# Extra TensorE matmuls before the two expert phases, gated on the row-scatter semaphores

A Trainium2 kernel in raw Bass, reviewed for correctness before it was run.

## The reference

~~~python
import numpy as np
import jax
import jax.numpy as jnp
def _softmax(x, axis=-1):
    return jax.nn.softmax(x, axis=axis)
def _gelu(x):
    return jax.nn.gelu(x, approximate=True)
def _silu(x):
    return jax.nn.silu(x)
def _sigmoid(x):
    return jax.nn.sigmoid(x)
def _layernorm(x, axis=-1, eps=1e-05):
    m = jnp.mean(x, axis=axis, keepdims=True)
    v = jnp.var(x, axis=axis, keepdims=True)
    return (x - m) / jnp.sqrt(v + eps)
def _scatter_add(tgt, idx, src, axis=0):
    return tgt.at[idx].add(src)
def _segment_sum(src, seg, n):
    return jax.ops.segment_sum(src, seg, n)
kernel_name = 'mk_early_fusion_d2_tok_img1024_r4_c97f48'
def setup_inputs(seed: int=0):
    np.random.seed(seed)
    _w = jnp.asarray
    def _rec_inputs():
        import jax
        import jax.numpy as jnp
        _rk = jax.random.key(seed)
        x = 7.22013e-05 + 1.00017 * jax.random.normal(jax.random.fold_in(_rk, 1), (4, 1, 512, 256), jnp.float32)
        txt = 1.55315e-05 + 0.0209517 * jax.random.normal(jax.random.fold_in(_rk, 2), (4, 77, 256), jnp.float32)
        return (x, txt)
    x, txt = _rec_inputs()
    def _L0_tok_setup():
        import jax, jax.numpy as jnp
        import numpy as np
        import math
        EMBED_DIM = 256
        NUM_HEADS = 16
        HEAD_DIM = EMBED_DIM // NUM_HEADS
        INPUT_DIM = 256
        key = jax.random.key(seed)
        k_x, k_wqkv, k_wout = jax.random.split(key, 3)
        x = jax.random.normal(k_x, (4, 1, 512, INPUT_DIM), dtype=jnp.float32)
        def xavier(k, shape):
            fan_out, fan_in = shape
            bound = math.sqrt(6.0 / (fan_in + fan_out))
            return jax.random.uniform(k, shape, jnp.float32, -bound, bound)
        w_qkv = xavier(k_wqkv, (3 * EMBED_DIM, INPUT_DIM))
        b_qkv = jnp.zeros((3 * EMBED_DIM,), jnp.float32)
        w_out = xavier(k_wout, (EMBED_DIM, EMBED_DIM))
        b_out = jnp.zeros((EMBED_DIM,), jnp.float32)
        return {'x': x, 'w_qkv': w_qkv, 'b_qkv': b_qkv, 'w_out': w_out, 'b_out': b_out}
    _L0_tok_all = _L0_tok_setup()
    _L0_tok_in = {k: v for k, v in _L0_tok_all.items() if k in ('w_qkv', 'b_qkv', 'w_out', 'b_out')}
    del _L0_tok_all
    def _L0_attn_setup():
        import jax, jax.numpy as jnp
        import numpy as np
        import math
        D_MODEL = 256
        D_STATE = 16
        DT_RANK = 64
        BATCH = 4
        SEQLEN = 512
        key = jax.random.key(seed)
        ks = jax.random.split(key, 4)
        u = jax.random.normal(ks[0], (BATCH, SEQLEN, D_MODEL), dtype=jnp.float32)
        A = jnp.tile(jnp.arange(1, D_STATE + 1, dtype=jnp.float32)[None, :], (D_MODEL, 1))
        A_log = jnp.log(A)
        D_skip = jnp.ones((D_MODEL,), dtype=jnp.float32)
        dt_init_std = DT_RANK ** (-0.5)
        dt_proj_w = jax.random.uniform(ks[1], (D_MODEL, DT_RANK), dtype=jnp.float32, minval=-dt_init_std, maxval=dt_init_std)
        dt_proj_b = jnp.zeros((D_MODEL,), dtype=jnp.float32)
        x_proj_w = jax.random.normal(ks[2], (DT_RANK + 2 * D_STATE, D_MODEL), dtype=jnp.float32) * D_MODEL ** (-0.5)
        return {'u': u, 'A_log': A_log, 'D_skip': D_skip, 'dt_proj_w': dt_proj_w, 'dt_proj_b': dt_proj_b, 'x_proj_w': x_proj_w}
    _L0_attn_all = _L0_attn_setup()
    _L0_attn_in = {k: v for k, v in _L0_attn_all.items() if k in ('A_log', 'D_skip', 'dt_proj_w', 'dt_proj_b', 'x_proj_w')}
    del _L0_attn_all
    def _L0_ffn_setup():
        import jax, jax.numpy as jnp
        import numpy as np
        B, S, D, E, F = (2, 512, 256, 14, 512)
        key = jax.random.key(seed)
        k = jax.random.split(key, 4)
        h = jax.random.normal(k[0], (B, S, D), dtype=jnp.float32)
        router_w = jax.random.normal(k[1], (D, E), dtype=jnp.float32) * 0.02
        w1 = jax.random.uniform(k[2], (E, D, F), dtype=jnp.float32, minval=-1.0, maxval=1.0) * float(np.sqrt(6.0 / D))
        w2 = jax.random.uniform(k[3], (E, F, D), dtype=jnp.float32, minval=-1.0, maxval=1.0) * float(np.sqrt(6.0 / F))
        b1 = jnp.zeros((E, F), dtype=jnp.float32)
        b2 = jnp.zeros((E, D), dtype=jnp.float32)
        return {'h': h, 'router_w': router_w, 'w1': w1, 'b1': b1, 'w2': w2, 'b2': b2}
    _L0_ffn_all = _L0_ffn_setup()
    _L0_ffn_in = {k: v for k, v in _L0_ffn_all.items() if k in ('router_w', 'w1', 'b1', 'w2', 'b2')}
    del _L0_ffn_all
    def _L1_attn_setup():
        import jax, jax.numpy as jnp
        import numpy as np
        D = 256
        key = jax.random.key(seed)
        ks = jax.random.split(key, 7)
        s = 1.0 / np.sqrt(D)
        X = jax.random.normal(ks[0], (4, 512, D), dtype=jnp.float32)
        Wq = jax.random.uniform(ks[1], (D, D), jnp.float32, -s, s)
        Wk = jax.random.uniform(ks[2], (D, D), jnp.float32, -s, s)
        Wv = jax.random.uniform(ks[3], (D, D), jnp.float32, -s, s)
        bq = jax.random.uniform(ks[4], (D,), jnp.float32, -s, s)
        bk = jax.random.uniform(ks[5], (D,), jnp.float32, -s, s)
        bv = jax.random.uniform(ks[6], (D,), jnp.float32, -s, s)
        return {'X': X, 'Wq': Wq, 'bq': bq, 'Wk': Wk, 'bk': bk, 'Wv': Wv, 'bv': bv}
    _L1_attn_all = _L1_attn_setup()
    _L1_attn_in = {k: v for k, v in _L1_attn_all.items() if k in ('Wq', 'bq', 'Wk', 'bk', 'Wv', 'bv')}
    del _L1_attn_all
    def _L1_ffn_setup():
        import jax, jax.numpy as jnp
        import numpy as np
        E = 128
        D = 256
        C = 64
        key = jax.random.key(seed)
        kx, kg, ke = jax.random.split(key, 3)
        x = jax.random.normal(kx, (4, 512, D), dtype=jnp.float32)
        wg = jax.random.normal(kg, (D, E), dtype=jnp.float32) * 0.02
        we = jax.random.normal(ke, (E, D, D), dtype=jnp.float32) * 0.02
        return {'x': x, 'wg': wg, 'we': we}
    _L1_ffn_all = _L1_ffn_setup()
    _L1_ffn_in = {k: v for k, v in _L1_ffn_all.items() if k in ('wg', 'we')}
    del _L1_ffn_all
    return {'x': x, 'txt': txt, 'L0_tok_w_qkv': _L0_tok_in['w_qkv'], 'L0_tok_b_qkv': _L0_tok_in['b_qkv'], 'L0_tok_w_out': _L0_tok_in['w_out'], 'L0_tok_b_out': _L0_tok_in['b_out'], 'L0_attn_A_log': _L0_attn_in['A_log'], 'L0_attn_D_skip': _L0_attn_in['D_skip'], 'L0_attn_dt_proj_w': _L0_attn_in['dt_proj_w'], 'L0_attn_dt_proj_b': _L0_attn_in['dt_proj_b'], 'L0_attn_x_proj_w': _L0_attn_in['x_proj_w'], 'L0_ffn_router_w': _L0_ffn_in['router_w'], 'L0_ffn_w1': _L0_ffn_in['w1'], 'L0_ffn_b1': _L0_ffn_in['b1'], 'L0_ffn_w2': _L0_ffn_in['w2'], 'L0_ffn_b2': _L0_ffn_in['b2'], 'L1_attn_Wq': _L1_attn_in['Wq'], 'L1_attn_bq': _L1_attn_in['bq'], 'L1_attn_Wk': _L1_attn_in['Wk'], 'L1_attn_bk': _L1_attn_in['bk'], 'L1_attn_Wv': _L1_attn_in['Wv'], 'L1_attn_bv': _L1_attn_in['bv'], 'L1_ffn_wg': _L1_ffn_in['wg'], 'L1_ffn_we': _L1_ffn_in['we']}
def reference(x, txt, L0_tok_w_qkv, L0_tok_b_qkv, L0_tok_w_out, L0_tok_b_out, L0_attn_A_log, L0_attn_D_skip, L0_attn_dt_proj_w, L0_attn_dt_proj_b, L0_attn_x_proj_w, L0_ffn_router_w, L0_ffn_w1, L0_ffn_b1, L0_ffn_w2, L0_ffn_b2, L1_attn_Wq, L1_attn_bq, L1_attn_Wk, L1_attn_bk, L1_attn_Wv, L1_attn_bv, L1_ffn_wg, L1_ffn_we):
    import jax
    import jax.numpy as jnp
    def _L0_tok_ref(x, w_qkv, b_qkv, w_out, b_out):
        import jax, jax.numpy as jnp
        import numpy as np
        import math
        EMBED_DIM = 256
        NUM_HEADS = 16
        HEAD_DIM = EMBED_DIM // NUM_HEADS
        INPUT_DIM = 256
        B, y, S, _ = x.shape
        qkv = jnp.einsum('bysd,ed->byse', x, w_qkv) + b_qkv
        qkv = qkv.reshape(B, S, NUM_HEADS, 3 * HEAD_DIM).transpose(0, 2, 1, 3)
        q, k, v = jnp.split(qkv, 3, axis=-1)
        logits = jnp.einsum('bhqd,bhkd->bhqk', q, k) / math.sqrt(HEAD_DIM)
        attn = jax.nn.softmax(logits, axis=-1)
        vals = jnp.einsum('bhqk,bhkd->bhqd', attn, v)
        vals = vals.transpose(0, 2, 1, 3).reshape(B, S, EMBED_DIM)
        return jnp.einsum('bse,oe->bso', vals, w_out) + b_out
    def _L0_attn_ref(u, A_log, D_skip, dt_proj_w, dt_proj_b, x_proj_w):
        import jax, jax.numpy as jnp
        import numpy as np
        import math
        D_MODEL = 256
        D_STATE = 16
        DT_RANK = 64
        BATCH = 4
        SEQLEN = 512
        xp = jnp.einsum('bld,kd->blk', u, x_proj_w)
        dlow = xp[..., :DT_RANK]
        Bm = xp[..., DT_RANK:DT_RANK + D_STATE]
        Cm = xp[..., DT_RANK + D_STATE:]
        delta = jax.nn.softplus(jnp.einsum('blr,dr->bld', dlow, dt_proj_w) + dt_proj_b)
        A = -jnp.exp(A_log)
        def step(h, xs):
            dt, b_t, c_t, u_t = xs
            dA = jnp.exp(dt[..., None] * A)
            dB = dt[..., None] * b_t[:, None, :]
            h = dA * h + dB * u_t[..., None]
            y_t = jnp.sum(h * c_t[:, None, :], axis=-1)
            return (h, y_t)
        h0 = jnp.zeros((u.shape[0], D_MODEL, D_STATE), dtype=u.dtype)
        xs = (jnp.moveaxis(delta, 1, 0), jnp.moveaxis(Bm, 1, 0), jnp.moveaxis(Cm, 1, 0), jnp.moveaxis(u, 1, 0))
        _, ys = jax.lax.scan(step, h0, xs)
        y = jnp.moveaxis(ys, 0, 1)
        return y + u * D_skip[None, None, :]
    def _L0_ffn_ref(h, router_w, w1, b1, w2, b2):
        import jax, jax.numpy as jnp
        import numpy as np
        B, S, D, E, F = (2, 512, 256, 14, 512)
        Bb, Ss, Dd = h.shape
        x = h.reshape(-1, Dd)
        logits = x @ router_w
        assignments = jnp.argmax(logits, axis=-1)
        probs = jax.nn.softmax(logits, axis=-1)
        weights = jnp.take_along_axis(probs, assignments[:, None], axis=1)[:, 0]
        hid = jnp.einsum('nd,edf->nef', x, w1) + b1
        hid = jax.nn.gelu(hid, approximate=False)
        all_out = jnp.einsum('nef,efd->ned', hid, w2) + b2
        sel = jnp.take_along_axis(all_out, assignments[:, None, None], axis=1)[:, 0, :]
        moe_out = (sel * weights[:, None]).reshape(Bb, Ss, Dd)
        return moe_out
    def _L1_attn_ref(X, Wq, bq, Wk, bk, Wv, bv):
        import jax, jax.numpy as jnp
        import numpy as np
        D = 256
        N, S, Dm = X.shape
        scale = jnp.asarray(Dm ** 0.5, X.dtype)
        Q = jnp.einsum('nsd,ed->nse', X, Wq) + bq
        K = jnp.einsum('nsd,ed->nse', X, Wk) + bk
        V = jnp.einsum('nsd,ed->nse', X, Wv) + bv
        scores = jnp.einsum('nqd,nkd->nqk', Q, K) / scale
        causal = jnp.triu(jnp.ones((S, S), dtype=bool), k=1)
        scores = jnp.where(causal, -jnp.inf, scores)
        weights = jax.nn.softmax(scores, axis=-1)
        return jnp.einsum('nqk,nkd->nqd', weights, V)
    def _L1_ffn_ref(x, wg, we):
        import jax, jax.numpy as jnp
        import numpy as np
        E = 128
        D = 256
        C = 64
        B, S, d = x.shape
        xt = x.reshape(-1, d)
        T = xt.shape[0]
        logits = xt @ wg
        gates = jax.nn.softmax(logits, axis=-1)
        e1 = jnp.argmax(gates, axis=-1)
        mask1 = jax.nn.one_hot(e1, E, dtype=logits.dtype)
        logits2 = jnp.where(mask1 > 0, -jnp.inf, logits)
        e2 = jnp.argmax(logits2, axis=-1)
        mask2 = jax.nn.one_hot(e2, E, dtype=logits.dtype)
        g1 = jnp.take_along_axis(gates, e1[:, None], 1)[:, 0]
        g2 = jnp.take_along_axis(gates, e2[:, None], 1)[:, 0]
        denom = jnp.maximum(g1 + g2, jnp.finfo(gates.dtype).eps)
        g1, g2 = (g1 / denom, g2 / denom)
        loc1 = jnp.take_along_axis(jnp.cumsum(mask1, axis=0), e1[:, None], 1)[:, 0].astype(jnp.int32) - 1
        counts1 = mask1.sum(axis=0)
        loc2 = (jnp.take_along_axis(jnp.cumsum(mask2, axis=0), e2[:, None], 1)[:, 0] + counts1[e2]).astype(jnp.int32) - 1
        v1 = (loc1 < C).astype(xt.dtype)
        v2 = (loc2 < C).astype(xt.dtype)
        idx1 = e1.astype(jnp.int32) * C + jnp.minimum(loc1, C - 1)
        idx2 = e2.astype(jnp.int32) * C + jnp.minimum(loc2, C - 1)
        buf = jnp.zeros((E * C, d), dtype=xt.dtype)
        buf = buf.at[idx1].add(xt * v1[:, None])
        buf = buf.at[idx2].add(xt * v2[:, None])
        yb = jnp.einsum('ecd,edf->ecf', buf.reshape(E, C, d), we).reshape(E * C, d)
        y = (g1 * v1)[:, None] * yb[idx1] + (g2 * v2)[:, None] * yb[idx2]
        return y.reshape(B, S, d)
    h = _L0_tok_ref(x, L0_tok_w_qkv, L0_tok_b_qkv, L0_tok_w_out, L0_tok_b_out)
    h = jnp.concatenate([h, txt], axis=1)
    h = h + _L0_attn_ref(_layernorm(h, axis=-1), L0_attn_A_log, L0_attn_D_skip, L0_attn_dt_proj_w, L0_attn_dt_proj_b, L0_attn_x_proj_w)
    h = h + _L0_ffn_ref(_layernorm(h, axis=-1), L0_ffn_router_w, L0_ffn_w1, L0_ffn_b1, L0_ffn_w2, L0_ffn_b2)
    h = h + _L1_attn_ref(_layernorm(h, axis=-1), L1_attn_Wq, L1_attn_bq, L1_attn_Wk, L1_attn_bk, L1_attn_Wv, L1_attn_bv)
    h = h + _L1_ffn_ref(_layernorm(h, axis=-1), L1_ffn_wg, L1_ffn_we)
    return h
_drawn_inputs = setup_inputs
def setup_inputs(seed=0):
    import zlib
    import numpy as np
    out = dict(_drawn_inputs(seed))
    spreads = {'L0_tok_b_qkv': (0.0, 0.1),
     'L0_tok_b_out': (0.0, 0.1),
     'L0_attn_D_skip': (1.0, 0.2),
     'L0_attn_dt_proj_b': (0.0, 0.1),
     'L0_ffn_b1': (0.0, 0.8),
     'L0_ffn_b2': (0.0, 0.8)}
    factors = {'L1_attn_Wq': 8.0,
     'L1_attn_bq': 26.742,
     'L1_attn_Wk': 8.0,
     'L1_attn_bk': 64.0,
     'L1_attn_bv': 7.518,
     'L1_ffn_we': 2.726}
    for name, (base, spread) in spreads.items():
        noise = np.random.default_rng([zlib.crc32(name.encode()), seed]).standard_normal(out[name].shape)
        drawn = base * np.exp(spread * noise) if base else spread * noise
        out[name] = jnp.asarray(drawn.astype(out[name].dtype))
    for name, factor in factors.items():
        out[name] = (out[name] * factor).astype(out[name].dtype)
    return out
~~~

## The kernel before

This version passed the check below.

Parts that the change does not touch are left out, as marked.

~~~python
import concourse.bass as bass
from concourse import mybir
from contextlib import ExitStack
def fusion_kernel(nc, A, out):
    F32, BF16, FP16, U32 = mybir.dt.float32, mybir.dt.bfloat16, mybir.dt.float16, mybir.dt.uint32
    ALU, ACT, AX = mybir.AluOpType, mybir.ActivationFunctionType, mybir.AxisListType
    P = 128
    NB, S, D = 4, 512, 256
    TXT = 77
    L = S + TXT
    LP = L + 1
    KC = D // P
    QT = S // P
    NT = QT + 1
    H, HD = 16, D // 16
    HG = H // 4
    HR = 32
    NU = HG * QT
    SLOTS = 4
    NS = 16
    RANK = 64
    EPS = 1e-5
    LT = NT * P
    NE2, CAP = 128, 64
    NP2 = NE2 // 2
    FT = 3
    FIN = 2 * FT + 1
    RING, LOAD = 32, 8
    PLACES, XG, YG = RING // LOAD + 2, 4, 3
    NGR = NE2 // LOAD
    GP = LOAD // 2
    DW = D + 1
    NOWHERE = 1 << 20
    TG = 4
    FEPS = 1.1920928955078125e-07
    NE1, FF = 14, 512
    FC = FF // P
    MT = (NB * L + NE1 * (P - 1)) // P
    XB = 4
    NF = NT * (NB - 1)
    PAIRS = [(t, min(t + 2, NF)) for t in range(0, NF, 2)] + [(t, t + 1) for t in range(NF, NB * NT)]
    NPF = (NF + 1) // 2
    ctx = ExitStack()
    with ctx:
        def sb(name, shape, dt=F32):
            return ctx.enter_context(nc.sbuf_tensor(name, shape, dt))
        def sem(name):
            return ctx.enter_context(nc.semaphore(name))
        def dram(name, shape, dt=F32):
            return nc.dram_tensor(name, shape, dt).ap()
        ps = ctx.enter_context(nc.psum_tensor("ps", [P, 8, 512], F32))
# ... lines 52 to 56 left out
        G = NB * NT
        GG = G // TG
# ... lines 59 to 66 left out
        def eb(name, shape, dt=F32):
            return early.enter_context(nc.sbuf_tensor(name, shape, dt))
# ... lines 69 to 80 left out
        OT = eb("OT", [P, HG, S])
# ... lines 82 to 114 left out
        def lb(name, shape, dt=F32):
            return late.enter_context(nc.sbuf_tensor(name, shape, dt))
        yg_place3 = ExitStack()
        yg = yg_place3.enter_context(nc.sbuf_tensor("yg", [P, G, D], F32))
# ... lines 119 to 122 left out
        tri = lb("tri", [P, P], BF16)
        onesm = lb("onesm", [P, P], BF16)
        real = lb("real", [P, G])
        iota1 = lb("iota1", [P, NE1])
# ... lines 127 to 132 left out
        first = lb("first", [P, G])
        hot = lb("hot", [P, G, NE1], BF16)
        cntA = lb("cntA", [P, NE1, NF])
        cumA = lb("cumA", [P, NE1, NF])
# ... lines 137 to 171 left out
        def tb(name, shape, dt=F32):
            return last.enter_context(nc.sbuf_tensor(name, shape, dt))
        yg_place = ExitStack()
        yg5 = yg_place.enter_context(nc.sbuf_tensor("yg5", [P, NB, 2, NT, D], F32))
        yg_place.close()
        ring = tb("ring", [P, RING, KC, D])
        wg = tb("wg", [P, KC, NE2])
        tri5 = tb("tri5", [P, 3, P], BF16)
        nottoken5 = tb("nottoken5", [P, G])
        home5 = tb("home5", [P, G + 1])
# ... lines 182 to 192 left out
        diag5 = diag_place.enter_context(nc.sbuf_tensor("diag5", [P, NB, NT - FT, 2, P], F32))
        diag_place.close()
        hot5 = tb("hot5", [P, G, 2, NE2], BF16)
        hsum = tb("hsum", [P, 2, 2, NE2], BF16)
        junk = tb("junk", [P, NT, 3, NE2])
# ... lines 198 to 211 left out
        def qb(name, shape, dt=F32):
            return turn4.enter_context(nc.sbuf_tensor(name, shape, dt))
# ... lines 214 to 312 left out
        act_ex = sem("act_ex")
        rows_out = sem("rows_out")
        tile_in = [sem(f"tile_in{v}") for v in range(XB)]
        pe_xg = sem("pe_xg")
# ... lines 317 to 359 left out
        pe_rank5 = sem("pe_rank5")
        dve_rank5 = sem("dve_rank5")
        c5 = sem("c5")
        dve_ex5 = sem("dve_ex5")
        dve_to5 = sem("dve_to5")
        rows5_out = [sem("rows5_out0"), sem("rows5_out1")]
        dve_dest5 = sem("dve_dest5")
        dve_dest = sem("dve_dest")
# ... lines 368 to 373 left out
        N_CONSTS = 11
        N_LAST = 5
        N_W4 = 4
        N_LATE = 10
# ... lines 378 to 391 left out
        SETS = ((0, 1), (2, 3), (5, 6))
        QG = HG - 1
        THIRD = 22
        TILES_AT = {7: 0, 8: 1, 10: 2, 11: 3, 13: 4}
        ADDS_AT = {9: 0, 12: 1, 14: 2}
        Y_ROUNDS = ((0, 2), (2, 4), (4, 5))
        def gap_bank(hg, which):
            return 5 + (2 * hg + which) % 3
        def q_bank(b, hg, which):
            if b == 0:
                return 4 if hg else which
            if b == 1:
                return 7
            return gap_bank(hg, which) if hg < QG else (4, 3)[which]
        def v_bank(b):
            return 7 if b == 1 else 4
        def turn_bank(b):
            return 7 if b < 2 else 4
        def score_set(b, v):
            if b != 1:
                return SETS[v % 3]
            if v < 2 * QT:
                return (5, 6)
            return ((5, 6), (3, 4))[v % 2] if v < THIRD else ((0, 1), (3, 4), (5, 6))[v % 3]
        def score_banks(b, v):
            lo, hi = score_set(b, v)
            return slice(lo, hi + 1)
        def freed_by(b, v):
            before = [n for n in range(max(0, v - 4), v) if score_set(b, n) == score_set(b, v)]
            return 2 * NU * b + before[-1] + 1 if before else None
        def turned_set(b, v):
            return SETS[v % 2] if b == 0 and v >= NU else SETS[v % 3]
        def turned_banks(b, v):
            lo, hi = turned_set(b, v)
            return slice(lo, hi + 1)
        def turned_free(b, v):
            before = [n for n in range(max(0, v - 3), v) if turned_set(b, n) == turned_set(b, v)]
            return 2 * NU * b + before[-1] + 1 if before else None
        def last_maxima(b, v):
            return max(n for n in range(2 * NU) if score_set(b, n) == turned_set(b, v)) + 1
        def y_bank(b):
            return 1 if b == NB - 2 else 7
        def rows_of(i):
            return P if i < QT else LP - S
        ROWS_AT = {1: (0,), 2: (1,), 3: (2,), 4: (3,), 6: (4,), 10: (5,), 11: (6, 7)}
        Y_AT = (4, 5, 6)
        CHOICE = 14
        def turned_state(q):
            return ps[:, 3 + q % 2, :]
        def scaled_state(q):
            return bc[:, q % SLOTS, 1, 0:S]
        V_HOME = ((5, 0), (5, 1), (6, 0), (7, 0), (7, 1))
        V_FIRST, V_REST = range(0, 3), range(3, NT)
        CHOICE_BANK = (3, 2, 7)
        TALLY_BANK = 7
        DIAG_AT = 3
        def rank_banks(part):
            return (3, 4) if part else (0, 1)
        def y_count(b, r):
            return len(Y_ROUNDS) * b + r + 1
        def units_ahead(n):
            return range(min(NU, 16 * n // 9), min(NU, 16 * (n + 1) // 9))
        def pieces(lo, hi):
            cuts = [lo] + [x for x in (S, 2 * S) if lo < x < hi] + [hi]
            return list(zip(cuts[:-1], cuts[1:]))
        A = {n: a.bitcast(BF16) if n in ("tri", "onesm", "tri5") else a for n, a in A.items()}
        block = ctx.enter_context(nc.Block())
        @block.sync
        def _(q):
            q.dma_start(xT[:, :, :], A["xT"][0]).then_inc(x_in, 16)
            q.dma_start(wqk[:, 0], A["wqk"][:, 0]).then_inc(wq_in, 16)
            q.dma_start(bqk[:, :, :], A["bqk"]).then_inc(bqk_in, 16)
            q.dma_start(wqk[:, 1:HG], A["wqk"][:, 1:HG]).then_inc(wq_rest_in, 16)
            q.dma_start(ident[:, :], A["ident"]).then_inc(consts_in, 16)
            q.dma_start(wv[:, :, :], A["wvT"]).then_inc(consts_in, 16)
            q.dma_start(wo[:, :, :], A["woT"]).then_inc(consts_in, 16)
            q.dma_start(bvb[:, :, :], A["bvb"]).then_inc(consts_in, 16)
            q.dma_start(bo[:, :], bias_rows("bo")).then_inc(consts_in, 16)
            q.dma_start(xpw[:, :, :], A["xpwT"]).then_inc(consts_in, 16)
            q.dma_start(dtw[:, :], A["dtwT"]).then_inc(consts_in, 16)
            q.dma_start(dtb[:, :], A["dtb"]).then_inc(consts_in, 16)
            q.dma_start(dskd[:, :, :], A["dskd"]).then_inc(consts_in, 16)
            q.dma_start(alog[:, :], A["alog"]).then_inc(consts_in, 16)
            q.dma_start(dsk[:, :], A["dsk"]).then_inc(consts_in, 16)
            q.wait_ge(pool_init, 2)
            for b in range(NB):
                q.dma_start(Hs[0:TXT, b * NT + QT, :], A["txt"][b]).then_inc(txt_in, 16)
            def load_x(b):
                q.wait_ge(pe_v, 2 * b)
                q.wait_ge(pe_q, 2 * HG * b)
                q.dma_start(xT[:, :, :], A["xT"][b]).then_inc(x_in, 16)
            def spread(b, n):
                k = NS * b + n
                if k >= SLOTS:
                    q.wait_ge(dve_dBu, k - SLOTS + 1)
                    q.wait_ge(dve_hC, min(k - SLOTS + 1, NS * (NB - 1)))
                if b == NB - 1:
                    q.dma_start(bc[:, k % SLOTS, 0, :],
                                bc_dram[b, 2 * n:2 * n + 1].to_broadcast([P, LP])).then_inc(bc_in[k % SLOTS], 16)
                    return
                q.dma_start(bc[:, k % SLOTS, :, :].rearrange("p w t -> p (w t)"),
                            bc_dram[b, 2 * n:2 * n + 2].rearrange("(o w) t -> o (w t)", o=1).to_broadcast([P, 2 * LP])).then_inc(bc_in[k % SLOTS], 16)
            load_x(1)
            q.dma_start(xs_dram.rearrange("(j p) d -> p j d", p=P),
                        zeros[:, :].rearrange("p (o d) -> p o d", o=1).to_broadcast([P, MT, DW])).then_inc(zero_out, 16)
            q.dma_start(ys_dram.rearrange("(j p) d -> p j d", p=P),
                        zeros[:, 0:D].rearrange("p (o d) -> p o d", o=1).to_broadcast([P, G, D])).then_inc(zero_out, 16)
# ... lines 499 to 502 left out
            for b in range(NB):
# ... lines 504 to 512 left out
                if b == NB - 1:
                    q.wait_ge(dve_h1, 2 * NB)
                    for dst, name in ((rw[:, :, :], "rw"), (tri[:, :], "tri"), (onesm[:, :], "onesm"), (real[:, :], "real"),
                                      (iota1[:, :], "iota1"), (iota128[:, :], "iota128"), (ramp[:, :], "ramp"),
                                      (keep[:, :], "keep1"), (nottoken[:, :], "nottoken")):
# ... lines 518 to 537 left out
            first_weights(1)
            q.wait_ge(rows_out, 16 * G)
            q.wait_ge(zero_out, 64)
            def tile_load(j, v, first):
# ... lines 542 to 551 left out
            for v in range(XB):
                tile_load(v, v, True)
                if v % 2:
                    for w in range(v + 1, min(v + 3, XB)):
# ... lines 556 to 567 left out
            for b in range(NB):
                q.dma_start(yg[:, NT * b:NT * (b + 1), :],
                            ys_dram.rearrange("(p n) d -> p n d", p=P)[:, NT * b:NT * (b + 1), :]).then_inc(yg_in[b], 16)
            for dst, name in ((wg[:, :, :], "wg"), (tri5[:, :, :], "tri5"), (home5[:, :], "home5"), (nottoken5[:, :], "nottoken"),
                              (iota5[:, :], "iota5")):
                q.dma_start(dst, A[name]).then_inc(last_in, 16)
# ... lines 574 to 582 left out
            q.wait_ge(zero_out, 64)
            q.wait_ge(rows5_out[0], 16 * G)
            q.wait_ge(rows5_out[1], 16 * G)
            def group_load(g):
                q.dma_start(xg5[:, g % XG, :, :],
# ... lines 588 to 610 left out
        def _(pe):
# ... lines 612 to 664 left out
            def scores(b, u, g):
# ... lines 666 to 682 left out
                for hh in (2 * g, 2 * g + 1):
                    m = nc.tensor.matmul(ps[:, banks.start + hh % 2, :], Qh[HR * hh:HR * (hh + 1), hg, P * i:P * (i + 1)],
                                         Kh[HR * hh:HR * (hh + 1), hg, :], start=True, stop=True)
                m.then_inc(pe_s, 1)
            def unit_scores(b, u):
# ... lines 688 to 718 left out
            def project_dt_part(b, room, c):
                pe.wait_ge(act_xp, b + 1)
                for lo, hi in pieces(c * LP, (c + 1) * LP):
                    m = nc.tensor.matmul(room[:, lo:hi], dtw[:, P * c:P * (c + 1)], xpo[0:RANK, lo - c * LP:hi - c * LP], start=True, stop=True)
                if c == KC - 1:
                    m.then_inc(pe_dt, 1)
# ... lines 725 to 727 left out
            def skip(b):
                for i in range(NT):
                    for c in range(KC):
                        nc.tensor.matmul(tail[0:rows_of(i), D * i + P * c:D * i + P * (c + 1)], uT[:, c, P * i:P * i + rows_of(i)], dskd[:, c, :],
                                         start=(i % 2 == 0 and c == 0), stop=False, skip_group_check=True)
            def turn_gates(b):
                pe.wait_ge(act_ut, b + 1)
# ... lines 735 to 756 left out
            def tscores(b, n):
# ... lines 758 to 762 left out
                for g in range(2):
# ... lines 764 to 769 left out
                    for hh in (2 * g, 2 * g + 1):
                        m = nc.tensor.matmul(ps[:, banks.start + hh % 2, :], Kh[HR * hh:HR * (hh + 1), hg, P * j:P * (j + 1)],
                                             Qh[HR * hh:HR * (hh + 1), hg, :], start=True, stop=True)
                    m.then_inc(pe_st, 1)
            def weighted(b, n):
# ... lines 775 to 801 left out
            def add_scaled(q):
# ... lines 803 to 805 left out
                nc.tensor.matmul(tail[0:rows, D * first:D * last], ident[0:rows, 0:rows], scaled_state(q)[0:rows, 0:D * (last - first)],
                                 start=False, stop=(q >= len(Y_ROUNDS) * (NS - 1)), skip_group_check=True).then_inc(pe_gs, 1)
            def turn_heads(b, hgs):
                for hg in hgs:
# ... lines 810 to 828 left out
            def turn_both_tile(b, i):
# ... lines 830 to 846 left out
                for c in range(KC):
                    at = D * (i - first) + P * c
                    dst = ps[0:rows, y_bank(b), at:at + P]
                    nc.tensor.matmul(dst, yS[:, c, tokens], ident[:, :], start=True, stop=False)
                    m = nc.tensor.matmul(dst, yodd[:, c, tokens], ident[:, :], start=False, stop=True)
                if i == last - 1:
                    m.then_inc(pe_yt, 1)
# ... lines 854 to 990 left out
            def route_rank(part):
                tiles = slice(NF, G) if part else slice(0, NF)
                width = NE1 * (tiles.stop - tiles.start)
                pe.wait_ge(dve_hot, part + 1)
                if part:
                    pe.wait_ge(dve_slots, 1)
                chosen = hot[:, tiles, :].rearrange("p g e -> p (g e)")
                earlier, all_rows = rank_banks(part)
                nc.tensor.matmul(ps[:, earlier, 0:width], tri[:, :], chosen, start=True, stop=True)
                nc.tensor.matmul(ps[:, all_rows, 0:width], onesm[:, :], chosen, start=True, stop=True).then_inc(pe_rank, 1)
            def one_expert():
                for p in range(NPF, len(PAIRS)):
                    route_turn(p)
                for p in range(NPF, len(PAIRS)):
                    route_logits(p)
                route_rank(1)
                pe.wait_ge(dve_te, 1)
                pe.wait_ge(w_in, 16 * NE1 + 16)
                def turn(j, v, first):
                    pe.wait_ge(tile_in[v], 2 * XB * (j - v) + 32)
                    if not first:
                        pe.wait_ge(act_xg, j - 1)
                    for c in range(KC):
                        m = nc.tensor.transpose(ps[:, v % 2, P * c:P * (c + 1)], xg[:, v, P * c:P * (c + 1)], ident[:, :])
                    m.then_inc(pe_xg, 1)
                def expert(j):
                    return pe.value_load(tei[0:1, bass.ds(j, 1)], min_val=0, max_val=NE1 - 1)
                def up(j, v, first):
                    u = v % 2
                    pe.wait_ge(act_xg, j + 1)
                    if not first:
                        pe.wait_ge(act_gelu, j - 1)
                    for f in range(FC):
                        for c in range(KC):
                            m = nc.tensor.matmul(ps[:, 2 + u, P * f:P * (f + 1)], W1[:, v, c, P * f:P * (f + 1)], xgT[:, u, c, :],
                                                 start=(c == 0), stop=(c == KC - 1))
                    m.then_inc(pe_up, 1)
                def down(j, u, first):
                    e = expert(j)
                    pe.wait_ge(act_gelu, j + 1)
                    if not first:
                        pe.wait_ge(dve_yo, j - 1)
                    for f in range(FC):
                        m = nc.tensor.matmul(ps[:, 6 + u, 0:D], hidT[:, u, f, :], W2[:, e, f, :], start=(f == 0), stop=(f == FC - 1))
                    m.then_inc(pe_down, 1)
                def step(j, v, first, left=2):
                    if left > 0:
                        up(j + 1, (v + 1) % XB, first and v < 1)
                    if left > 1:
                        turn(j + 2, (v + 2) % XB, False)
                    down(j, v % 2, first and v < 2)
                turn(0, 0, True)
                up(0, 0, True)
                turn(1, 1, True)
                for v in range(XB):
                    step(v, v, True)
                with pe.Fori(1, (MT - 2) // XB) as i:
                    for v in range(XB):
                        step(XB * i + v, v, False, 2)
                for j in range((MT - 2) // XB * XB, MT):
                    step(j, j % XB, False, MT - 1 - j)
            def turn_row(t, bank):
                pe.wait_ge(act_xa5, t + 1)
                for c in range(KC):
                    m = nc.tensor.transpose(ps[:, bank, P * c:P * (c + 1)], xa5[:, t, P * c:P * (c + 1)], ident[:, :])
                m.then_inc(pe_xaT5, 1)
            def logits(t, bank):
                pe.wait_ge(act_xaT5, t + 1)
                for c in range(KC):
                    m = nc.tensor.matmul(ps[:, bank, D:D + NE2], xaT5[:, t % 2, c, :], wg[:, c, :], start=(c == 0), stop=(c == KC - 1))
                m.then_inc(pe_lg5, 1)
            def rank(b, banks, part):
                pe.wait_ge(dve_hot5, b + 1)
                if b:
                    pe.wait_ge(act_hsum, b)
                def pair(t):
                    return hot5[:, NT * b + t, :, :].rearrange("p k e -> p (k e)")
                def earlier():
                    return hsum[:, (b - 1) % 2, :, :].rearrange("p k e -> p (k e)")
                for t in range(2 * part, min(2 * part + 2, NT)):
                    dst = ps[:, banks[part], D * (t % 2):D * (t % 2 + 1)]
                    m = nc.tensor.matmul(dst, tri5[:, 0, :], pair(t), start=True, stop=(b == 0 and t == 0))
                    for before in range(t):
                        m = nc.tensor.matmul(dst, tri5[:, 1, :], pair(before), start=False, stop=(b == 0 and before == t - 1))
                    if b:
                        m = nc.tensor.matmul(dst, tri5[:, 1, :], earlier(), start=False, stop=True)
                if part == 2:
                    taken = ps[:, banks[part], D:D + NE2]
                    for t in range(NT):
                        m = nc.tensor.matmul(taken, tri5[:, 1, :], hot5[:, NT * b + t, 0, :], start=(t == 0), stop=(b == 0 and t == NT - 1))
                    if b:
                        m = nc.tensor.matmul(taken, tri5[:, 1, :], hsum[:, (b - 1) % 2, 0, :], start=False, stop=True)
                m.then_inc(pe_rank5, 1)
            def tally(b, bank):
                pe.wait_ge(dve_hot5, b + 1)
                dst = ps[:, bank, 0:D]
                for t in range(NT):
                    m = nc.tensor.matmul(dst, tri5[:, 2, :], hot5[:, NT * b + t, :, :].rearrange("p k e -> p (k e)"),
                                         start=(t == 0), stop=(b == 0 and t == NT - 1))
                if b:
                    m = nc.tensor.matmul(dst, tri5[:, 2, :], hsum[:, (b - 1) % 2, :, :].rearrange("p k e -> p (k e)"),
                                         start=False, stop=True)
                m.then_inc(pe_rank5, 1)
            def causal():
# ... lines 1095 to 1125 left out
                def attend(b):
# ... lines 1127 to 1136 left out
                    def row_turn(i):
                        if i in (1, 2):
                            pe.wait_ge(dve_lg5, NT * (b - 1) + i)
                        if i == 3 and b >= 2:
                            pe.wait_ge(dve_rank5, 3 * (b - 2) + 1)
                        if i == QT:
                            pe.wait_ge(dve_lg5, NT * (b - 1) + QT)
# ... lines 1144 to 1152 left out
                    for i in range(NT):
# ... lines 1154 to 1169 left out
                        elif i == NT - 1 and not last:
                            if b >= 2:
                                pe.wait_ge(dve_rank5, 3 * (b - 2) + 2)
                            turned(b + 1)
                        if b and i:
# ... lines 1175 to 1191 left out
                        if b >= 2 and i == QT:
                            pe.wait_ge(dve_rank5, 3 * (b - 1))
                            tally(b - 2, TALLY_BANK)
                pe.wait_ge(w4_in, 16 * N_W4)
                turned(0)
                project(0)
                for b in range(NB):
                    attend(b)
                    if b + 1 < NB:
                        project(b + 1)
            def two_experts():
                b = NB - 1
                logits(NT * b - 1, 3)
                pe.wait_ge(dve_h4, G)
                homes = (0, 2, 4, 6, 0)
                for i in range(NT):
                    if i == QT:
                        pe.wait_ge(dve_lg5, NT * b + 1)
                    turn_row(NT * b + i, homes[i])
                    if i:
                        logits(NT * b + i - 1, homes[i - 1])
                    if 1 <= i <= 3:
                        rank(b - 1, (1, 5, 7), i - 1)
                    if i == 3:
                        pe.wait_ge(dve_lg5, NT * b)
                        tally(b - 1, 3)
                logits(G - 1, homes[NT - 1])
                rank(b, (3, 1, 5), 0)
                pe.wait_ge(dve_rank5, 3 * (b - 1) + 1)
                rank(b, (3, 1, 5), 1)
                pe.wait_ge(dve_rank5, 3 * (b - 1) + 2)
                rank(b, (3, 1, 5), 2)
                def turn(j):
                    g, m = j // GP, j % GP
                    if m == 0:
                        pe.wait_ge(tile_in[g % XG], tile5_loads(g % XG, g // XG + 1))
                    if j >= 2:
                        pe.wait_ge(act_xg5, j - 1)
                    for c in range(KC):
                        t = nc.tensor.transpose(ps[:, j % 2, P * c:P * (c + 1)], xg5[:, g % XG, m, P * c:P * (c + 1)], ident[:, :])
                    t.then_inc(pe_xg5, 1)
                def multiply(j):
                    g, m = j // GP, j % GP
                    if m == 0:
                        pe.wait_ge(ring_in[g % PLACES], 16 * (g // PLACES + 1))
                    pe.wait_ge(act_xg5, j + 1)
                    if j >= 4:
                        pe.wait_ge(dve_y5, j - 3)
                    for c in range(KC):
                        for k in range(2):
                            t = nc.tensor.matmul(ps[CAP * k:CAP * (k + 1), 2 + j % 4, 0:D], xgT5[:, j % 2, c, CAP * k:CAP * (k + 1)],
                                                 weights_of(g % PLACES)[:, 2 * m + k, c, :], start=(c == 0), stop=(c == KC - 1))
                    t.then_inc(pe_y5, 1)
                turn(0)
                for j in range(NP2):
                    if j + 1 < NP2:
                        turn(j + 1)
                    multiply(j)
                pe.wait_ge(dve_diag5, NB)
                for b in range(NB):
                    pe.wait_ge(yg_in[b], 16 + 16)
                    if b >= 2:
                        pe.wait_ge(dve_h5, FIN * (b - 1))
                    for i in range(FT, NT):
                        at = D * (i - FT)
                        for k in range(2):
                            t = nc.tensor.matmul(ps[:, 6 + b % 2, at:at + D], diag5[:, b, i - FT, k, :], yg5[:, b, k, i, :],
                                                 start=(k == 0), stop=(k == 1))
                    t.then_inc(pe_y5, 1)
            first_front()
            first_back()
            first_chain()
            back_ahead(1, 0)
            for b in range(1, NB - 1):
                front(b + 1, b)
                back_ahead(b + 1, b)
            last_scan()
            one_expert()
            causal()
            two_experts()
        @block.scalar
        def _(act):
            def take_q(b, hg, which):
                bank = q_bank(b, hg, which)
                act.wait_ge(pe_q, 2 * (HG * b + hg) + which + 1)
                nc.scalar.activation((Kh if which else Qh)[:, hg, :], ps[:, bank, :], ACT.Identity, bias=bqk[:, hg, which:which + 1]).then_inc(act_q, 1)
            def take_v(b, half):
                act.wait_ge(pe_v, 2 * b + half + 1)
                nc.scalar.activation(Vh[:, 2 * half:2 * half + 2, :, 0:HD].rearrange("p i h d -> p (i h) d"),
                                     ps[:, v_bank(b), :].rearrange("p (h d) -> p h d", d=HD), ACT.Copy).then_inc(act_v, 1)
            def standard_deviations(b):
                act.wait_ge(dve_stats, b + 1)
                nc.scalar.activation(rstd[:, :], mv[:, :, 1], ACT.Ln).then_inc(act_std, 1)
                act.wait_ge(act_std, 2 * b + 1)
                nc.scalar.activation(rstd[:, :], rstd[:, :], ACT.Exp, scale=-0.5).then_inc(act_std, 1)
            def normalise(b):
                act.wait_ge(dve_rstd, b + 1)
                for i in range(NT):
                    v = nc.scalar.activation(xn[:, i, :], Hs[:, b * NT + i, :], ACT.Identity, bias=nbias[:, i:i + 1], scale=rstd[:, i:i + 1])
                v.then_inc(act_xn, 1)
            def take_u(b, room):
                act.wait_ge(pe_ut, b + 1)
                nc.scalar.activation(uT[:, :, :], room[:, 0:KC * LT].rearrange("p (c t) -> p c t", c=KC)[:, :, 0:LP], ACT.Copy).then_inc(act_ut, 1)
            def take_x(b, room):
# ... lines 1296 to 1465 left out
            def one_expert():
# ... lines 1467 to 1485 left out
                act.wait_ge(dve_te, 1)
                turned(0, 0, True)
                turned(1, 1, True)
                gelu(0, 0, True)
                turned(2, 0, False)
                gelu(1, 1, True)
                turned(3, 1, False)
                with act.Fori(1, (MT - 2) // 2) as i:
# ... lines 1494 to 1615 left out
        def _(pool):
# ... lines 1617 to 1644 left out
            for part, tiles in enumerate((range(NF), range(NF, G))):
                pool.wait_ge(act_xa, len(PAIRS) if part else NPF)
                pool.wait_ge(dve_slots, part + 1)
                for t in tiles:
                    nc.gpsimd.indirect_dma_start(xs_dram, bass.IndirectOffsetOnAxis(slots[:, t:t + 1], 0), xa[:, t, :], None,
                                                 bounds_check=MT * P - 1, oob_is_err=False).then_inc(rows_out, 16)
            def result(j, v):
                pool.wait_ge(dve_yo, j + 1)
# ... lines 1653 to 1663 left out
            def scatter(t, k):
                nc.gpsimd.indirect_dma_start(xs5_dram, bass.IndirectOffsetOnAxis(to5[:, k, t:t + 1], 0), xa5[:, t, :], None,
                                             bounds_check=NE2 * CAP - 1, oob_is_err=False).then_inc(rows5_out[k], 16)
            nc.gpsimd.tensor_copy(xa5[:, :, D:DW].rearrange("p g o -> p (g o)"), home5[:, 0:G]).then_inc(pool_home5, 1)
            pool.wait_ge(pool_home5, 1)
            for b in range(NB):
                pool.wait_ge(act_xa5, NT * (b + 1))
                if b:
                    pool.wait_ge(rows5_out[1], 16 * NT * b)
                for i in range(NT):
                    if i % 2 == 0:
# ... lines 1675 to 1686 left out
        def _(dve):
            def maxima(b, u, g):
# ... lines 1689 to 1692 left out
                nc.vector.tensor_reduce(slots32(mxn[:, hg % 2, i, :])[:, 2 * g:2 * g + 2, HD], ps[:, score_banks(b, 2 * u + g), :], AX.X, ALU.max,
                                        negate=True).then_inc(dve_max, 1)
            def minus(b, hg):
                dve.wait_ge(pe_mt, HG * b + hg + 1)
# ... lines 1697 to 1892 left out
            def route_choice(part):
# ... lines 1894 to 1906 left out
                link3(nc.vector.tensor_tensor(first[:, tiles], first[:, tiles], nottoken[:, tiles], ALU.add))
                nc.vector.tensor_tensor(hot[:, tiles, :], order, per_tile(first), ALU.is_equal).then_inc(dve_hot, 1)
                nc.vector.tensor_tensor(lg[:, tiles, :], lg[:, tiles, :], per_tile(slotf), ALU.subtract).then_inc(dve_ex, 1)
            def place(tiles, cum, part):
# ... lines 1911 to 1914 left out
            def store_places(tiles):
                dve.wait_ge(dve_ex, 2 if tiles.start else 1)
                link3(nc.vector.tensor_tensor(pos[:, tiles, :], pos[:, tiles, :], hot[:, tiles, :], ALU.mult))
                link3(nc.vector.tensor_reduce(slotf[:, tiles], pos[:, tiles, :], AX.X, ALU.add))
                nc.vector.tensor_tensor(slots[:, tiles], slotf[:, tiles], nottoken[:, tiles], ALU.add).then_inc(dve_slots, 1)
# ... lines 1920 to 1988 left out
            def one_expert():
# ... lines 1990 to 2010 left out
                for v in range(XB):
                    result(v, v, True)
                with dve.Fori(1, MT // XB) as i:
                    for v in range(XB):
# ... lines 2015 to 2059 left out
            def hots(b):
# ... lines 2061 to 2068 left out
                link5(nc.vector.tensor_tensor(bm5[:, :, :], i85[:, :, 0:2],
                                              nottoken5[:, tiles].rearrange("p (m o) -> p m o", o=1).to_broadcast([P, NT, 2]), ALU.add))
                nc.vector.tensor_tensor(hot5[:, tiles, :, :].rearrange("p m k e -> p (m k) e"),
                                        iota5[:, :].rearrange("p (o e) -> p o e", o=1).to_broadcast(many),
                                        bm5[:, :, :].rearrange("p m (k o) -> p (m k) o", o=1).to_broadcast(many),
                                        ALU.is_equal).then_inc(dve_hot5, 1)
            def first_rows(b, banks, part):
# ... lines 2076 to 2080 left out
                for t in tiles:
                    for k in range(2):
                        ins = nc.vector.tensor_tensor_reduce(out=junk[:, t, k, :], in0=hot5[:, NT * b + t, k, :],
                                                             in1=ps[:, banks[part], D * (t % 2) + NE2 * k:D * (t % 2) + NE2 * (k + 1)],
                                                             scale=1.0, scalar=0.0, op0=ALU.mult, op1=ALU.add,
                                                             accum_out=loc[:, NT * b + t, k:k + 1])
                if part == 2:
                    if b == NB - 1:
                        nc.vector.tensor_copy(c1[:, :], ps[:, banks[part], D:D + NE2])
                    second_counts(b, ps[:, banks[part], D:D + NE2]).then_inc(dve_rank5, 1)
                else:
                    ins.then_inc(dve_rank5, 1)
                dve.wait_ge(dve_rank5, 3 * b + part + 1)
                nc.vector.tensor_scalar(over5[:, own], loc[:, span, 0], float(CAP - 1), float(NOWHERE), ALU.is_gt, ALU.mult)
                link5(nc.vector.scalar_tensor_tensor(out=row5[:, own], in0=bm5[:, own, 0], scalar=float(CAP), in1=loc[:, span, 0],
                                                     op0=ALU.mult, op1=ALU.add))
                nc.vector.tensor_tensor(to5[:, 0, span], over5[:, own], row5[:, own], ALU.add).then_inc(dve_to5, 1)
            def second_counts(b, taken):
                for t in range(NT):
                    ins = nc.vector.tensor_tensor_reduce(out=junk[:, t, 2, :], in0=hot5[:, NT * b + t, 1, :], in1=taken,
                                                         scale=1.0, scalar=0.0, op0=ALU.mult, op1=ALU.add,
                                                         accum_out=add5[:, NT * b + t:NT * b + t + 1])
# ... lines 2103 to 2279 left out
def layouts(x, txt, L0_tok_w_qkv, L0_tok_b_qkv, L0_tok_w_out, L0_tok_b_out, L0_attn_A_log, L0_attn_D_skip,
# ... lines 2281 to 2302 left out
    def rows(v):
        return np.tile(np.asarray(v, np.float32), (128, 1))
    dskd = np.zeros((128, 2, 128), np.float32)
    dskd[np.arange(128), :, np.arange(128)] = np.asarray(L0_attn_D_skip).reshape(2, 128).T
    return {
# ... lines 2308 to 2327 left out
        "tri": ones_bf16(np.triu(np.ones((128, 128)), 1)),
        "onesm": ones_bf16(np.ones((128, 128))),
        "real": token.astype(np.float32),
        "nottoken": ((1 - token) * (1 << 20)).astype(np.float32),
# ... lines 2332 to 2340 left out
        "we": c(np.asarray(L1_ffn_we).reshape(128, 2, 128, 256).transpose(2, 0, 1, 3)),
        "tri5": ones_bf16(np.stack([np.triu(np.ones((128, 128)), 1), np.ones((128, 128)), np.eye(128)], 1)),
        "iota5": rows(np.arange(128)),
        "home1": ((1 << 20) - np.arange(20) - 20 * np.arange(128)[:, None]).astype(np.float32),
        "home5": c(np.concatenate([(1 << 20) - np.arange(20) // 5 * 10 - np.arange(20) % 5 - 40 * np.arange(128)[:, None], np.arange(128)[:, None] % 64], 1).astype(np.float32)),
    }
def kernel(**inputs):
# ... lines 2348 to 2353 left out
    args = {n: nc.dram_tensor(f"in_{n}", a.shape, _mybir.dt.from_np(a.dtype), kind="ExternalInput").ap() for n, a in arrays.items()}
    out = nc.dram_tensor("out", (4, 589, 256), _mybir.dt.float32, kind="ExternalOutput").ap()
# ... lines 2356 to 2359 left out
~~~

## The change

The change keeps TensorE's clock warm through the gaps in which the scattered rows travel to DRAM and back before each mixture-of-experts phase. Once the row scatters are nearly finished, TensorE issues twelve matmuls over operands already in SBUF into a PSUM bank that the coming expert matmuls do not use. The results are never read. The first real transposes and matmuls of `one_expert` and `two_experts` should then run at the full clock.

~~~diff
--- before.py
+++ after.py
@@ -444,8 +444,9 @@
         V_FIRST, V_REST = range(0, 3), range(3, NT)
         CHOICE_BANK = (3, 2, 7)
         TALLY_BANK = 7
         DIAG_AT = 3
+        IDLE_TURNS = 12
         def rank_banks(part):
             return (3, 4) if part else (0, 1)
         def y_count(b, r):
             return len(Y_ROUNDS) * b + r + 1
@@ -1038,8 +1039,11 @@
                         up(j + 1, (v + 1) % XB, first and v < 1)
                     if left > 1:
                         turn(j + 2, (v + 2) % XB, False)
                     down(j, v % 2, first and v < 2)
+                pe.wait_ge(rows_out, 16 * (G - 2))
+                for _ in range(IDLE_TURNS):
+                    nc.tensor.matmul(ps[:, 4, 0:NE1 * G], onesm[:, :], hot[:, :, :].rearrange("p g e -> p (g e)"), start=True, stop=True)
                 turn(0, 0, True)
                 up(0, 0, True)
                 turn(1, 1, True)
                 for v in range(XB):
@@ -1241,8 +1245,12 @@
                         for k in range(2):
                             t = nc.tensor.matmul(ps[CAP * k:CAP * (k + 1), 2 + j % 4, 0:D], xgT5[:, j % 2, c, CAP * k:CAP * (k + 1)],
                                                  weights_of(g % PLACES)[:, 2 * m + k, c, :], start=(c == 0), stop=(c == KC - 1))
                     t.then_inc(pe_y5, 1)
+                pe.wait_ge(dve_rank5, 3 * b)
+                pe.wait_ge(rows5_out[1], 16 * (G - 2))
+                for _ in range(IDLE_TURNS):
+                    nc.tensor.matmul(ps[:, 7, 0:2 * D], tri5[:, 1, :], hot5[:, 0:2, :, :].rearrange("p m k e -> p (m k e)"), start=True, stop=True)
                 turn(0)
                 for j in range(NP2):
                     if j + 1 < NP2:
                         turn(j + 1)
~~~

## The check

The check is the build for the chip, then a run in the instruction-level simulator with its race detector on. The run must end, and the outputs must be finite and agree with the reference within bounds. The ways it can end:

A. it passes
B. a data race: two accesses to the same memory (SBUF, PSUM or DRAM) that nothing orders, a PSUM bank conflict among them
C. a semaphore race: a wait that different increments can meet, or an increment or clear that is not ordered with a wait and can change what the wait sees
D. deadlock or hang: instructions wait on each other for ever, whether the build finds the cycle, the simulator stops, or the run times out
E. NaN or inf turns up in an output or on the way
F. wrong values: finite, but they differ from the reference by more than the check allows
G. a read of memory that was never written or still holds another tile's data, or an access out of bounds
H. the build refuses the kernel: no space, an operand or instruction that the hardware rules do not allow, or a check of the builder such as low-precision accumulation
I. the chip stops the program with an error

## The review, before the run

**Shapes and rules.** With NB = 4 and NT = 5, G = 20.
- The first block writes `ps[:, 4, 0:NE1 * G]`, 280 fp32 columns. The second writes `ps[:, 7, 0:2 * D]`, 512 columns, exactly one bank.
- Operands are bf16 on both sides. `hot5[:, 0:2]` flattens contiguously to 2·2·128 = 512.
- `start=True, stop=True` leaves no accumulation group open. Safe.

**Bank 4, first block.** `route_rank(1)` wrote it through `rank_banks(1) = (3, 4)`, and VectorE reads the counts.
- TensorE has passed `pe.wait_ge(dve_te, 1)`, and the tile-to-expert table should need those counts.
- 18 finished scatters also include at least three of part 1, which Pool issues only after `dve_slots` reaches 2.
- `one_expert` then uses banks 0–3, 6 and 7. Safe.

**`hot` and `onesm`.** `route_rank(1)` waited for `dve_hot` = 2, so all 20 tiles are written. Later buffers over the same SBUF, such as `ring`, are loaded after results that depend on `pe_down`. TensorE signals that behind these matmuls. Probably safe.

**Bank 7, second block.** Its last user is `rank(b - 1, (1, 5, 7), 2)`. VectorE finishes reading with `dve_rank5` = 3·2+3 = 9, and `pe.wait_ge(dve_rank5, 3 * b)` asks for 9. Expert matmuls use banks 0–5, and the diagonal matmuls return to 6 and 7 later in TensorE order. Safe.

**`hot5[:, 0:2]` against `diag5`.** `diag_place.close()` comes directly before `hot5 = tb(...)`, so the two share bytes.
- `diag5` is 4·2·2·128·4 = 8192 bytes per partition. `hot5` uses 512 bytes per tile, so `diag5[:, 0]` covers tiles 0–3, including both tiles now read.
- The old last TensorE reads were guarded by `pe_rank5`; the new reads come after it.
- If VectorE builds `diag5` while the scatters run, nothing orders its write after these reads.
- If it builds them inside the result loop, as `DIAG_AT = 3` suggests, it has waited on `pe_y5`, which follows the new matmuls. The writer is not shown, so this stays open.

**Deadlock.** Both waits ask for 288 of an eventual 320. The scatters need ranks, slots and copied rows whose TensorE work is all issued before the new waits. No cycle.

**The two DMA waits deserve the least trust.** Pool issues all `rows_out` scatters with `.then_inc(rows_out, 16)`: 15 in part 0 and 5 in part 1, with no wait on `rows_out` between them.
- `pe.wait_ge(rows_out, 16 * (G - 2))` asks for 288 while up to 20 DMAs are outstanding. Any 18 of them, or a mixture of engine increments from all 20, can meet it.
- For the second wait, Pool holds at `rows5_out[1]` = 16·15 = 240 before the last batch, then has five scatters outstanding. 288 needs three of those five, in any combination.
- The Trainium skill's DMA page ("DMA: Bandwidth & Descriptors") says completion is not FIFO per issuing engine, and that in-flight DMAs sharing a semaphore can fill each other's count.
- The older waits visible here avoid this. `q.wait_ge(rows_out, 16 * G)` takes the full count. Pool's `16 * NT * b` is reached with nothing newer issued on that semaphore. `tile_in`, `ring_in`, `bc_in` and `yg_in` are split by slot or batch.
- The new waits are the only partial counts in view. No data depends on which scatters landed, so values would stay right, but a detector that wants each wait met by a definite set of increments should object at the first one.

**Numerics.** Nothing reads the new outputs, and no existing operand is changed.

Chances: A 27%, B 13%, C 54%, D 2%, E 1%, F 1%, G 1%, H 1%, I 0%.

Forecast: C

## The result

The version failed with a semaphore race.

~~~text
SemaphoreRace: PE (I-2808) waits for semaphore $180 rows_out >= 288, which can be met by Pool (I-6749) (incremented it to 16), Pool (I-6752) (incremented it to 32), Pool (I-6755) (incremented it to 48), Pool (I-6758) (incremented it to 64), Pool (I-6761) (incremented it to 80), Pool (I-6764) (incremented it to 96), Pool (I-6767) (incremented it to 112), Pool (I-6770) (incremented it to 128), Pool (I-6773) (incremented it to 144), Pool (I-6776) (incremented it to 160), Pool (I-6779) (incremented it to 176), Pool (I-6782) (incremented it to 192), Pool (I-6785) (incremented it to 208), Pool (I-6788) (incremented it to 224), Pool (I-6791) (incremented it to 240), Pool (I-6796) (incremented it to 256), Pool (I-6799) (incremented it to 272), Pool (I-6802) (incremented it to 288) and also by Pool (I-6755) (incremented it to 48), Pool (I-6758) (incremented it to 64), Pool (I-6761) (incremented it to 80), Pool (I-6764) (incremented it to 96), Pool (I-6767) (incremented it to 112), Pool (I-6770) (incremented it to 128), Pool (I-6773) (incremented it to 144), Pool (I-6776) (incremented it to 160), Pool (I-6779) (incremented it to 176), Pool (I-6782) (incremented it to 192), Pool (I-6785) (incremented it to 208), Pool (I-6788) (incremented it to 224), Pool (I-6791) (incremented it to 240), P [cut]
~~~

## The repair

A later version passed the same check. Against the failing version:

~~~diff
--- before.py
+++ after.py
@@ -439,19 +439,19 @@
         def turned_state(q):
             return ps[:, 3 + q % 2, :]
         def scaled_state(q):
             return bc[:, q % SLOTS, 1, 0:S]
         V_HOME = ((5, 0), (5, 1), (6, 0), (7, 0), (7, 1))
         V_FIRST, V_REST = range(0, 3), range(3, NT)
         CHOICE_BANK = (3, 2, 7)
         TALLY_BANK = 7
         DIAG_AT = 3
-        IDLE_TURNS = 12
+        IDLE = 9
         def rank_banks(part):
             return (3, 4) if part else (0, 1)
         def y_count(b, r):
             return len(Y_ROUNDS) * b + r + 1
         def units_ahead(n):
             return range(min(NU, 16 * n // 9), min(NU, 16 * (n + 1) // 9))
         def pieces(lo, hi):
             cuts = [lo] + [x for x in (S, 2 * S) if lo < x < hi] + [hi]
             return list(zip(cuts[:-1], cuts[1:]))
@@ -1034,20 +1034,20 @@
                     for f in range(FC):
                         m = nc.tensor.matmul(ps[:, 6 + u, 0:D], hidT[:, u, f, :], W2[:, e, f, :], start=(f == 0), stop=(f == FC - 1))
                     m.then_inc(pe_down, 1)
                 def step(j, v, first, left=2):
                     if left > 0:
                         up(j + 1, (v + 1) % XB, first and v < 1)
                     if left > 1:
                         turn(j + 2, (v + 2) % XB, False)
                     down(j, v % 2, first and v < 2)
-                pe.wait_ge(rows_out, 16 * (G - 2))
-                for _ in range(IDLE_TURNS):
+                pe.wait_ge(rows_out, 16 * G)
+                for _ in range(IDLE):
                     nc.tensor.matmul(ps[:, 4, 0:NE1 * G], onesm[:, :], hot[:, :, :].rearrange("p g e -> p (g e)"), start=True, stop=True)
                 turn(0, 0, True)
                 up(0, 0, True)
                 turn(1, 1, True)
                 for v in range(XB):
                     step(v, v, True)
                 with pe.Fori(1, (MT - 2) // XB) as i:
                     for v in range(XB):
                         step(XB * i + v, v, False, 2)
@@ -1241,20 +1241,20 @@
                     pe.wait_ge(act_xg5, j + 1)
                     if j >= 4:
                         pe.wait_ge(dve_y5, j - 3)
                     for c in range(KC):
                         for k in range(2):
                             t = nc.tensor.matmul(ps[CAP * k:CAP * (k + 1), 2 + j % 4, 0:D], xgT5[:, j % 2, c, CAP * k:CAP * (k + 1)],
                                                  weights_of(g % PLACES)[:, 2 * m + k, c, :], start=(c == 0), stop=(c == KC - 1))
                     t.then_inc(pe_y5, 1)
                 pe.wait_ge(dve_rank5, 3 * b)
-                pe.wait_ge(rows5_out[1], 16 * (G - 2))
-                for _ in range(IDLE_TURNS):
+                pe.wait_ge(rows5_out[1], 16 * G)
+                for _ in range(IDLE // 2 + 1):
                     nc.tensor.matmul(ps[:, 7, 0:2 * D], tri5[:, 1, :], hot5[:, 0:2, :, :].rearrange("p m k e -> p (m k e)"), start=True, stop=True)
                 turn(0)
                 for j in range(NP2):
                     if j + 1 < NP2:
                         turn(j + 1)
                     multiply(j)
                 pe.wait_ge(dve_diag5, NB)
                 for b in range(NB):
                     pe.wait_ge(yg_in[b], 16 + 16)
~~~

## Why

**The fault.** The first added wait is `pe.wait_ge(rows_out, 16 * (G - 2))`. With G = 20 it asks for 288. `rows_out` is raised only by Pool's row scatters, each ending `.then_inc(rows_out, 16)`.

Pool issues them for `enumerate((range(NF), range(NF, G)))`, with NF = 15: 15 scatters in part 0 and 5 in part 1. That makes 20 increments and a final value of 320.

Between scatters Pool waits only on `act_xa` and `dve_slots`, never on `rows_out`. All 20 can therefore be in flight together, and nothing fixes the order in which they complete.

The value 288 needs 18 increments out of 20. Leaving out any two gives another set that meets the wait, so passing it does not say which scatters have landed.

**The message.** The first set in the tool text holds 18 Pool instructions, from I-6749 ("incremented it to 16") to I-6802 ("incremented it to 288"). They step by 3 except from I-6791 to I-6796. That gap follows the fifteenth, where part 1's two Pool waits stand.

The second set starts at I-6755 ("incremented it to 48"), so it leaves out I-6749 and I-6752. To reach 18 it would have to run through the twentieth scatter, but the printed text is cut before that.

**The second wait.** `pe.wait_ge(rows5_out[1], 16 * (G - 2))` has the same form. Pool's `pool.wait_ge(rows5_out[1], 16 * NT * b)` settles the count at 240 before the last batch. Unless the lines left out of Pool's loop order them, the remaining 48 can be any three of that batch's five scatters. The printed error names only `rows_out`. Whether the checker would also reject this wait by itself was not run.

**The repair.** Two lines matter: `pe.wait_ge(rows_out, 16 * G)` and `pe.wait_ge(rows5_out[1], 16 * G)`. The value 320 needs all 20 increments, so only one set can meet each wait.

This is a cure: each wait now means that every scatter on its semaphore has finished. The sync queue already took both semaphores at `16 * G` in the version that passed. The price is that the extra matmuls start later, after the last scatter rather than near the end.

The failing run shows that the first of these waits had to change. The second rests on the same arithmetic.

Replacing `IDLE_TURNS = 12` with `IDLE = 9`, and the second loop's count with `IDLE // 2 + 1` (5), changes only how many matmuls are issued. It has nothing to do with the race. The smaller change that keeps twelve turns and alters only the two waits was not run.

**Not settled.** The failing run does not show whether a second fault lay behind this one. The repaired version keeps the same operands, banks 4 and 7 and the `dve_rank5` wait, and it passed. That speaks against a data race on those banks or on the bytes shared by `hot5` and `diag5`. No timing is shown, so the benefit of the extra matmuls is not measured.

## On a chip

Probably no wrong values on a chip: the extra matmuls read `hot`, `onesm`, `hot5` and `tri5` rather than the scattered rows, nothing reads their results, and the loads of scattered rows wait for the full `16 * G`. The ambiguity would only move the moment at which they start. This rests on the code, and on the Trainium skill's "DMA: Bandwidth & Descriptors", by which DMAs in flight on one semaphore can fill each other's count; no chip run is shown.

## The review in hindsight

The review was right, and named the first wait as the one the checker would reject.

The deciding step was to compare the awaited value with the number of increments that may be outstanding: "asks for 288 while up to 20 DMAs are outstanding. Any 18 of them" can meet it. It also checked that Pool has no wait on `rows_out` between the scatters. It then set the new waits against older ones that take a full count or a settled batch. Finally it kept apart whether any data depends on the wait and whether the checker accepts it, and so did not forecast a pass.

One small looseness: the bank 4 paragraph says "18 finished scatters", while the later paragraph allows a mixture of engine increments from all 20. Under a mixture 288 does not mean 18 finished. The conclusion there still holds, because part 0 can supply at most 240, so part 1 must have been issued.

The `diag5` point was left open for lack of the writer's lines. The repaired version passes with the same reads.

## What to carry to other kernels

When a new wait is put on a semaphore that several DMAs raise, compare its value with the increments that may be outstanding at that moment. A value below their total can be met by different subsets, and the race detector rejected such a wait here although it served only timing and no data depended on it. Wait for the full count, as the repair does, or for a total that every engine raising the semaphore has waited for, itself or through a wait on another engine that has, before issuing more.
